# A change to a kernel

A Trainium2 kernel in Tile for eight cores. Each change is traced through the code before it is run; then its result is given, and at the end why.

## The inputs

From the reference program:

~~~python
kernel_name = 'mk_sandwich_d1_jaxref_r8_be3f50'
~~~

The reference program's inputs, by name, type and shape, before any split over the cores:

~~~text
L0_attn_x: bfloat16 [8, 1024, 128]
L0_attn_Wq: bfloat16 [512, 128]
L0_attn_Wk: bfloat16 [512, 128]
L0_attn_Wv: bfloat16 [512, 128]
L0_attn_Wo: bfloat16 [128, 512]
L0_ffn_router_prob: bfloat16 [4, 256, 4]
L0_ffn_norm_w: bfloat16 [128]
L0_ffn_norm_b: bfloat16 [128]
L0_ffn_q_w: bfloat16 [128, 128]
L0_ffn_q_b: bfloat16 [128]
L0_ffn_k_w: bfloat16 [128, 128]
L0_ffn_k_b: bfloat16 [128]
L0_ffn_v_w: bfloat16 [128, 128]
L0_ffn_v_b: bfloat16 [128]
L0_ffn_o_w: bfloat16 [128, 128]
L0_ffn_o_b: bfloat16 [128]
~~~

## The kernel

This version passes the check below. Parts that the changes do not touch are left out, as marked.

~~~python
import numpy as np
import ml_dtypes
from concourse import mybir
import concourse.bass as bass
from concourse.replica_groups import get_cc_xor_peer_info
F32 = mybir.dt.float32
BF = mybir.dt.bfloat16
ALU = mybir.AluOpType
ACTF = mybir.ActivationFunctionType
# ... lines 10 to 15 stand in the diff
C_END = C_CENTER + 512
def _consts():
    ident = np.eye(128, dtype=np.float32)
    perm = np.zeros((128, 128), np.float32)
    for j in range(128):
        perm[j ^ 8, j] = 1.0
    place = np.zeros((2, 128, 128), np.float32)
    for g in range(2):
        for h in range(4):
            for r in range(16):
                place[g, 64 * g + 16 * h + r, 32 * h + r] = 1.0
    hmask = np.zeros((128, 4), np.float32)
    for h in range(4):
        hmask[32 * h:32 * h + 32, h] = 1.0
    tri = np.zeros((128, 2, 64), np.float32)
    for a in range(2):
        for p in range(64):
            tri[: min(128, 2 * p + a + 1), a, p] = 1.0
    center = np.zeros((128, 4, 128), np.float32)
    for e in range(4):
        m = 128 >> e
        center[:m, e, :] = -1.0 / 128.0
        center[:m, e, :m] += np.eye(m)
    mats = np.concatenate([ident, perm, place[0], place[1], hmask, tri.reshape(128, 128),
                           center.reshape(128, 512)], axis=1)
    small = np.zeros((128, 8), np.float32)
    for e in range(4):
        small[: 128 >> e, e] = 1.0
    for h in range(4):
        small[32 * h + 16, 4] = 1.0
    small[:, 5] = -0.5
    d = np.arange(128) % 32
    inv = 1.0 / 10000.0 ** (2.0 * d / 64.0)
    ang = inv[:, None] * np.arange(1024)[None, :]
    sign = np.where((np.arange(128) % 64) < 32, -1.0, 1.0)[:, None]
    cos = np.cos(ang).reshape(128, 4, 1, 256)
# ... lines 52 to 58 stand in the diff
        self.ops, self.tile = [], None
    def alloc(self):
        self.tile = self.pool.tile(self.shape, self.dt, name=self.kind, tag=self.kind, bufs=self.bufs)
    def __getitem__(self, k):
        return self.tile[k]
class _Op:
    def __init__(self, engs, fn, ready, anchor, name):
        self.engs, self.fn, self.ready, self.anchor, self.name = engs, fn, ready, anchor, name
        self.preds, self.succs, self.bufs = {}, {}, []
        self.end = self.eng = None
UNITS = [(0, 0), (0, 1), (0, 2), (0, 3), (1, 0), (1, 1), (1, 2), (1, 3), (2, 0), (3, 0), (2, 1), (3, 1), (2, 2), (3, 2), (2, 3), (3, 3)]
ALL2 = [("2", e, g, [j]) for j in range(0, 8) for e, g in ((0, 0), (0, 1), (1, 0))]
ALL2 += [("2", 2, 0, [j, j + 1]) for j in (0, 2, 4, 6)]
ALL2 += [("2", 3, 0, [0, 1, 2, 3]), ("2", 3, 0, [4, 5, 6, 7])]
# ... lines 73 to 78 stand in the diff
class _Graph:
    def __init__(self):
        self.ops, self.writer, self.readers = [], {}, {}
    def op(self, engs, fn, r=(), w=(), ready=0.0, anchor=None, name=""):
        o = _Op(engs, fn, ready, anchor, name)
        for k in list(r) + list(w):
            b = k[0] if isinstance(k, tuple) else k
            if isinstance(b, _Buf) and b not in o.bufs:
                o.bufs.append(b)
                b.ops.append(o)
        for k in r:
            if k in self.writer:
                o.preds[self.writer[k]] = 1
            self.readers.setdefault(k, {})[o] = 1
        for k in w:
            if k in self.writer:
                o.preds[self.writer[k]] = 1
            o.preds.update(self.readers.get(k, {}))
            self.writer[k] = o
            self.readers[k] = {}
        o.preds.pop(o, None)
        for p in o.preds:
            p.succs[o] = 1
        self.ops.append(o)
        return o
    def schedule(self, horizon):
        ops = self.ops
        for o in reversed(ops):
            c = min(o.engs.values())
            lst = (o.anchor if o.anchor is not None else horizon) - (0.0 if o.anchor is not None else c)
# ... lines 109 to 111 left out
        free = {"P": 0.0, "A": 0.0, "V": 0.0, "G": 0.0, "D": 0.0}
        allocs = {}
        todo = list(ops)
# ... lines 115 to 118 left out
        while avail:
            best = {}
            for o in avail:
                slot = 0.0
                for b in o.bufs:
                    prev = allocs.setdefault(b.kind, [])
                    if b not in prev and len(prev) >= b.bufs:
                        slot = max([slot] + [99e9 if x.end is None else x.end + LAT[x.eng] for x in prev[-b.bufs].ops])
# ... lines 127 to 129 left out
                for e, c in o.engs.items():
                    t = max(o.ready, slot, free[e])
                    for p in o.preds:
                        t = max(t, p.end + (SELF[e] if p.eng == e else LAT[p.eng]))
                    if opt is None or t + c + BIAS[e] < opt[0] + opt[2] + BIAS[opt[1]]:
                        opt = (t, e, c)
                best.setdefault(opt[1], []).append((opt[0], o.lst, opt[2], o))
            assert best, [o.name or hex(id(o)) for o in avail]
            pick = None
            for e, cand in best.items():
                t0 = min(x[0] for x in cand)
                x = min((x for x in cand if x[0] <= t0 + 0.1), key=lambda x: (x[1], x[0]))
                if pick is None or x[0] < pick[1][0]:
                    pick = (e, x)
            e, (t, _, c, o) = pick
            o.eng, o.start, o.end = e, t, t + c
            free[e] = o.end
            o.new = [b for b in o.bufs if b not in allocs[b.kind]]
            for b in o.new:
                allocs[b.kind].append(b)
            order.append(o)
            avail.remove(o)
            for s in o.succs:
                npred[s] -= 1
                if not npred[s]:
                    avail.append(s)
        assert len(order) == len(ops), [o.name for o in ops if o.end is None][:20]
        return order
def kernel(tc, ins, outs):
# ... lines 159 to 184 stand in the diff
    ENG = {"A": A, "V": V, "G": G, "P": T, "D": SP}
    nosync = mybir.DependencyInfo(mybir.DependencyClass.NoSync, mybir.DependencyReason.DATA)
    graph = _Graph()
    op = graph.op
    def mm(shape, dt=F32):
        return _Buf("mm", ps_mm, 2, shape, dt)
    def wk(kind, shape, dt, bufs):
        return _Buf(kind, wp, bufs, shape, dt)
    def cA(n):
        return 0.05 + n * 0.000833
    def cV(n, rate=1, ptr=False):
        return (n / rate + (125 if ptr else 65)) / 960.0
    def cP(*ns):
        return sum(max(0.03, n / 2000.0) for n in ns)
    def copy(eng, o, i):
        if eng is A:
            A.copy(o, i)
        else:
            eng.tensor_copy(out=o, in_=i)
    def affine(eng, o, i, scale, bias):
        if eng is A:
            A.activation(o, i, ACTF.Identity, bias=bias, scale=1.0 if scale is None else scale)
        elif scale is None:
            eng.tensor_scalar(out=o, in0=i, scalar1=bias, scalar2=None, op0=ALU.add)
        else:
            eng.tensor_scalar(out=o, in0=i, scalar1=scale, scalar2=bias, op0=ALU.mult, op1=ALU.add)
    x_sb = cp.tile([128, 4, 2, 128], BF, name="x_sb")
    x_v = ins["L0_attn_x"][0].rearrange("(c p t) e -> c p (t e)", p=128, t=2)
    mats = cp.tile([128, C_END], BF, name="mats")
    w_nat = {n: cp.tile([128, 4, 128], BF, name="nat_" + n) for n in ("Wq", "Wk", "Wv")}
    def load_w(eng, n):
        eng.dma_start(out=w_nat[n][:].rearrange("p t e -> p (t e)"),
                      in_=ins["L0_attn_" + n][:, :].rearrange("(p t) e -> p (t e)", t=4))
    rope = cp.tile([128, 4, 2, 256], BF, name="rope")
    rope_dv = rope_d[:, :].rearrange("p (c k t) -> p c k t", c=4, k=2)
    wo_nat = cp.tile([128, 512], BF, name="nat_Wo")
    small = cp.tile([128, 8], F32, name="small")
    f_nat = cp.tile([128, 4, 128], BF, name="f_nat")
    cols = cp.tile([128, 5], BF, name="cols")
    SP.dma_start(out=x_sb[:, 0].rearrange("p t e -> p (t e)"), in_=x_v[0])
    A.dma_start(out=mats[:, 0:256], in_=mats_d[:, 0:256])
    load_w(SP, "Wq")
    load_w(A, "Wk")
    SP.dma_start(out=rope[:, 0:1], in_=rope_dv[:, 0:1])
    load_w(A, "Wv")
    A.dma_start(out=small[:], in_=small_d[:, :])
    SP.dma_start(out=mats[:, 256:C_END], in_=mats_d[:, 256:C_END])
    SP.dma_start(out=x_sb[:, 1].rearrange("p t e -> p (t e)"), in_=x_v[1])
    SP.dma_start(out=rope[:, 1:4], in_=rope_dv[:, 1:4])
    for c in range(2, 4):
        SP.dma_start(out=x_sb[:, c].rearrange("p t e -> p (t e)"), in_=x_v[c])
    SP.dma_start(out=wo_nat[:], in_=ins["L0_attn_Wo"][:, :])
    for i, n in enumerate(("q", "k", "v", "o")):
        SP.dma_start(out=f_nat[:, i, :], in_=ins[f"L0_ffn_{n}_w"][:, :])
    with nc.allow_non_contiguous_dma(reason="tiny bias vectors"):
        for i, n in enumerate(("norm_w", "norm_b", "q_b", "v_b", "o_b")):
            SP.dma_start(out=cols[:, i:i + 1], in_=ins["L0_ffn_" + n][:].unsqueeze(1))
    R_X = [2.5, 5.5, 7.5, 8.0]
    R_ID, R_W, R_ROPE, R_LATE = 3.0, {"Wq": 3.3, "Wk": 3.7, "Wv": 4.5}, [4.0, 7.0, 7.0, 7.0], 12.0
    ident = mats[:, C_IDENT:C_IDENT + 128]
    perm = mats[:, C_PERM:C_PERM + 128]
    place = [mats[:, C_PLACE:C_PLACE + 128], mats[:, C_PLACE + 128:C_PLACE + 256]]
    hmask = mats[:, C_HMASK:C_HMASK + 4]
    tri = mats[:, C_TRI:C_TRI + 128]
    center = mats[:, C_CENTER:C_CENTER + 512]
    expo_t = cp.tile([128, 1], F32, name="expo")
    expo = expo_t[:]
    NQ = 6
    qbd = [cp.tile([128, 2, 256], BF, name=f"qbd{k}") for k in range(NQ)]
    zeros = cp.tile([128, 512], BF, name="zeros")
    vaug = cp.tile([128, 8, 8, 65], BF, name="vaug")
    v2aug = cp.tile([128, 8, 8, 17], BF, name="v2aug")
    kT = [cp.tile([128, 1024], BF, name=f"kT{p}") for p in range(4)]
    k2T = cp.tile([128, 2, 1024], BF, name="k2T")
    negA = [cp.tile([128, 2, 128], BF, name=f"negA{i}") for i in range(2)]
    attn2 = [cp.tile([128, 2, 128], BF, name=f"attn2_{e}") for e in range(4)]
    recs = cp.tile([128, 64 + 30], F32, name="recs")
    ptl = [cp.tile([128, 2, 512], BF, name=f"ptl{i}") for i in range(3)]
    acc2 = ps_a2.tile([128, 30, 17], F32, name="acc2")
    warm = cp.tile([128, 8], F32, name="warm")
    def zero(t, pat):
# ... lines 266 to 271 stand in the diff
    op({"A": 1.4}, lambda e: A.activation(warm[:], zeros[:, 0:8], ACTF.Exp), r=["zeros"])
    op({"G": 0.3}, lambda e: G.memset(vaug[:, :, :, 64:65], 1.0), w=[("v", j) for j in range(8)])
    for i in range(3):
        op({"G": 0.3}, lambda e, i=i: G.memset(ptl[i][:, 1].rearrange("p (b t) -> p b t", b=4)[:, :, 0:64], 0.0),
           w=[("ptl", i)])
    op({"G": 0.3}, lambda e: G.memset(v2aug[:, :, :, 16:17], 1.0), w=[("v2", j) for j in range(8)])
    for i in range(2):
        op({"G": 0.14}, zero(negA[i], "p a t -> p (a t)"), w=[("negA", i)])
    for e_ in range(1, 4):
        op({"G": 0.14}, zero(attn2[e_], "p a t -> p (a t)"), w=[("attn2", e_)])
    op({"P": 0.45}, lambda e: T.matmul(acc2[:].rearrange("p a d -> p (a d)"), lhsT=zeros[:, 0:128], rhs=zeros[:, 0:510],
                                       start=True, stop=False, skip_group_check=True), r=["zeros"], w=["acc2"])
    def stats(src_key, src_fn, tag, centered=False):
        st, mv = wk("st" + tag, [128, 2, 6], F32, 2), wk("mv" + tag, [128, 2, 2], F32, 4)
        for a in range(2):
            op({"V": cV(128)}, lambda e, a=a: V.bn_stats(out=st[:, a, :], in_=src_fn(a)), r=[src_key], w=[st] if a == 0 else [(st, 1)])
        for a in range(2):
            op({"V": 0.075}, lambda e, a=a: V.bn_aggr(out=mv[:, a, :], in_=st[:, a, :]),
               r=[st, (st, 1)], w=[mv] if a == 0 else [(mv, 1)])
        return mv
    def rsqrt(src, tag, s1, s2, bufs=4):
        va, r = wk("va" + tag, [128, 2], F32, 2), wk("r" + tag, [128, 2], F32, bufs)
        if s2 is None:
            op({"V": 0.07}, lambda e: V.tensor_scalar(out=va[:], in0=src[:, :, 1], scalar1=s1, scalar2=None, op0=ALU.add),
               r=[src, (src, 1)], w=[va])
        else:
            op({"V": 0.07}, lambda e: V.tensor_scalar(out=va[:], in0=src[:, :, 1], scalar1=s1, scalar2=s2,
                                                      op0=ALU.mult, op1=ALU.add), r=[src, (src, 1)], w=[va])
        op({"G": 0.66}, lambda e: G.tensor_tensor(out=r[:], in0=va[:], in1=expo.to_broadcast([128, 2]), op=ALU.pow),
           r=[va, "expo"], w=[r])
        return r
    xnT = [cp.tile([128, 256], BF, name=f"xnT{c}") for c in range(4)]
    wT = {}
    def ln(c):
        xc = x_sb[:, c]
        op({"D": 0.0}, lambda e: None, w=[("x", c)], ready=R_X[c] - 2.2)
        mv = stats(("x", c), lambda a: xc[:, a, :], "x")
        r = rsqrt(mv, "x", EPS, None)
        xn = wk("xn", [128, 2, 128], BF, 2)
        for a in range(2):
            op({"V": 0.22, "G": 0.77}, lambda e, a=a: e.tensor_scalar(out=xn[:, a, :], in0=xc[:, a, :], scalar1=mv[:, a, 0:1],
                                                           scalar2=r[:, a:a + 1], op0=ALU.subtract, op1=ALU.mult),
               r=[("x", c), mv, (mv, 1), r], w=[xn] if a == 0 else [(xn, 1)])
        pt = mm([128, 2, 128], BF)
        def tr(e):
            for a in range(2):
                T.transpose(pt[:, a, :], xn[:, a, :], ident)
        op({"P": cP(128, 128)}, tr, r=[xn, (xn, 1)], w=[pt], ready=R_ID)
        op({"A": cA(256), "V": cV(256)}, lambda e: copy(e, xnT[c][:].rearrange("e (p a) -> e a p", a=2), pt[:]),
           r=[pt], w=[("xnT", c)], name=f"xnT{c}")
    def wt(name, variants):
        pt = _Buf("s", ps_s, 2, [128, 2, 4, 128], BF)
        for i, (idm, sfx) in enumerate(variants):
            def tr(e, i=i, idm=idm):
                for t in range(4):
                    T.transpose(pt[:, i, t, :], w_nat[name][:, t, :], idm)
            op({"P": 4 * 0.1}, tr, w=[(pt, i)], ready=max(R_ID, R_W[name]))
            w = wT[name + sfx] = cp.tile([128, 512], BF, name="T_" + name + sfx)
            op({"A": cA(512), "V": cV(512)}, lambda e, i=i, w=w: copy(
# ... lines 331 to 333 left out
    def swap_group(c, pg):
        qs, qw = (wk(n, [128, GROUP, 2, 256], BF, 6 // GROUP) for n in ("qs", "qw"))
        for i in range(GROUP):
            pa = mm([128, 2, 256])
            sl = slice(128 * (GROUP * pg + i), 128 * (GROUP * pg + i) + 128)
# ... lines 339 to 349 left out
    def qk(c, p):
        sl = slice(128 * p, 128 * p + 128)
        ta, tb = (wk(n, [128, 2, 256], BF, 4) for n in ("ta", "tb"))
        if c < ROT:
            for k, (sfx, t) in enumerate((("", ta), ("R", tb))):
                pa = mm([128, 2, 256])
# ... lines 356 to 360 left out
                op({"V": cV(512)}, lambda e, pa=pa, t=t, k=k: V.tensor_tensor(
                    out=t[:], in0=pa[:], in1=rope[:, c, k:k + 1, :].to_broadcast([128, 2, 256]), op=ALU.mult),
                   r=[pa], w=[t], ready=R_ROPE[c], name=f"rope{c}{p}")
# ... lines 364 to 368 left out
                op({"V": cV(512, 2), "G": 1.24}, lambda e, src=src, t=t, k=k: e.tensor_tensor(
                    out=t[:], in0=src[:, i], in1=rope[:, c, k:k + 1, :].to_broadcast([128, 2, 256]), op=ALU.mult),
                   r=[src, (src, i)], w=[t], ready=R_ROPE[c], name=f"rope{c}{p}")
        op({"V": cV(256, 2), "G": 0.62}, lambda e: e.tensor_tensor(
            out=kT[p][:, 256 * c:256 * c + 256], in0=ta[:, 1, :], in1=tb[:, 1, :], op=ALU.add), r=[ta, tb],
           w=[("k", c, p)])
        for b in range(2):
            rs = slice(64 * b, 64 * b + 64)
            op({"V": cV(256, 2), "G": 0.62}, lambda e, b=b, rs=rs: e.tensor_tensor(
                out=qbd[qix[c, p]][rs, b, :], in0=ta[rs, 0, :], in1=tb[rs, 0, :], op=ALU.add),
               r=[ta, tb], w=[("q", qix[c, p])] if b == 0 else [("qh", qix[c, p])])
    def vproj(c):
        for a in range(2):
            pv = mm([128, 8, 64])
# ... lines 383 to 387 left out
    woT = cp.tile([128, 4, 128], BF, name="woT")
    fT = cp.tile([128, 5, 128], BF, name="fT")
    owT = cp.tile([128, 4, 128], BF, name="owT")
    qbias = cp.tile([128, 2], F32, name="qbias")
    colf = cp.tile([128, 5], F32, name="colf")
    wseg = cp.tile([128, 3, 4], F32, name="wseg")
    obB = cp.tile([128, 128], BF, name="obB")
    def late():
        op({"D": 0.0}, lambda e: None, w=["late"], ready=R_LATE - 2.2)
        pt = mm([128, 4, 128])
# ... lines 398 to 419 left out
        op({"V": 0.07}, lambda e: V.tensor_copy(out=qbias[:], in_=pb[:]), r=[pb], w=["qbias"])
        op({"V": 0.07}, lambda e: V.tensor_copy(out=colf[:], in_=cols[:]), r=["late"], w=["colf"])
        for i in range(3):
            k = (0, 1, 3)[i]
            op({"V": 0.12}, lambda e, i=i, k=k: V.tensor_scalar(out=wseg[:, i, :], in0=small[:, 0:4], scalar1=colf[:, k:k + 1],
                                                           scalar2=None, op0=ALU.mult), r=["colf"], w=[("wseg", i)])
        op({"V": 0.1, "G": 0.3}, lambda e: e.tensor_copy(out=obB[:], in_=cols[:, 4:5].to_broadcast([128, 128])),
           r=["late"], w=["obB"])
    nlast = [0]
    def step1(c, p, jj, anchor, acc):
# ... lines 430 to 444 left out
        if last:
# ... lines 446 to 456 left out
            op({"V": cV(256, 2), "G": 0.6}, lambda e: e.tensor_tensor(out=lo, in0=lo, in1=mk, op=ALU.mult),
               w=[("ptl", i)])
            op({"V": cV(256, 2), "G": 0.6}, lambda e: e.tensor_tensor(out=hi, in0=hi, in1=mk, op=ALU.mult),
               w=[("ptlh", i)])
            rd = [("ptl", i), ("ptlh", i)]
            pt = t
        else:
            pt = wk("pt", [128, 2, 512], BF, 8)
            op({"A": cA(1024)}, lambda e: A.activation(pt[:], s[:], ACTF.Exp, scale=0.125), r=[s], w=[pt], anchor=anchor)
            rd = [pt]
        def pvf(e):
            first = None
            for u in range(2):
                j = jj + u
                for b in range(2):
                    for a in range(2):
# ... lines 473 to 475 left out
                        if j == 0:
                            if first is None:
                                first = m_
                            else:
                                tc.add_manual_dep(m_.ins, first.ins.name, nosync, reason="bank clear first")
        op({"P": 0.3}, pvf, r=rd + [("v", jj), ("v", jj + 1), "a1"], w=[acc], name=f"pv{c}{p}{jj}")
    def fin(c, p, acc):
        rec = recs[:, 16 * c + 4 * p:16 * c + 4 * p + 4]
        at = wk("at", [128, 4, 64], BF, 16)
        op({"V": 0.1}, lambda e: V.reciprocal(out=rec, in_=acc[:, :, 64]), r=[acc], w=[("rec", c, p)])
        op({"V": cV(256)}, lambda e: V.tensor_tensor(out=at[:], in0=acc[:, :, 0:64],
                                                     in1=rec.unsqueeze(2).to_broadcast([128, 4, 64]), op=ALU.mult),
           r=[acc, ("rec", c, p)], w=[at, "a1"])
        pt = mm([128, 2, 128], BF)
# ... lines 490 to 493 left out
        aT = wk(f"aT{p}", [128, 2, 128], BF, 4)
        op({"A": cA(256), "V": cV(256, 2)}, lambda e: copy(e, aT[:], pt[:]), r=[pt], w=[aT])
        return aT
    x1k, tck = {}, {}
    k0bd = cp.tile([128, 2, 4, 64], BF, name="k0bd")
    q2bd = {}
    def post(c, aTs):
        po = mm([128, 2, 128])
# ... lines 502 to 506 left out
        mv = stats(po, lambda a: po[:, a, :], "o")
        r = rsqrt(mv, "o", EPS, None)
        x1 = x1k[c] = cp.tile([128, 2, 128], F32, name=f"x1_{c}")
        for a in range(2):
            op({"V": 0.263}, lambda e, a=a: V.scalar_tensor_tensor(
                out=x1[:, a, :], in0=po[:, a, :], scalar=r[:, a:a + 1], in1=x_sb[:, c, a, :], op0=ALU.mult, op1=ALU.add),
               r=[po, r, ("x", c)], w=[("x1", c, a)])
        op({"V": 0.0}, lambda e: None, r=[("x1", c, 0), ("x1", c, 1)], w=[("x1", c)])
        mt = stats(("x1", c), lambda a: x1[:, a, :], "t")
        rz = rsqrt(mt, "z", 1.0 + EPS, EPS * EPS)
        z = wk("z", [128, 2, 128], BF, 2)
        for a in range(2):
            op({"V": 0.256}, lambda e, a=a: e.tensor_scalar(out=z[:, a, :], in0=x1[:, a, :], scalar1=mt[:, a, 0:1],
                                                            scalar2=rz[:, a:a + 1], op0=ALU.subtract, op1=ALU.mult),
               r=[("x1", c), mt, (mt, 1), rz], w=[z] if a == 0 else [(z, 1)])
        pz = mm([128, 2, 128], BF)
# ... lines 523 to 526 left out
        zT = wk("zT", [128, 256], BF, 4)
# ... lines 528 to 533 left out
            op({"V": 0.256, "G": 0.77}, lambda e, a=a: e.tensor_scalar(
                out=tc_[:, a, :], in0=x1[:, a, :], scalar1=mt[:, a, 0:1], scalar2=rt[:, a:a + 1], op0=ALU.subtract,
                op1=ALU.mult), r=[("x1", c), mt, (mt, 1), rt], w=[("tc", c, a)])
        nh = 8 >> c
# ... lines 538 to 545 left out
        pv = mm([128, 2, 8, 16])
# ... lines 547 to 553 left out
        if c == 0:
            for g in range(2):
                op({"G": 0.6}, lambda e, g=g: G.tensor_tensor(
                    out=k0bd[:, g], in0=k2T[:, g, 0:64].unsqueeze(1).to_broadcast([128, 4, 64]),
                    in1=hmask.unsqueeze(2).to_broadcast([128, 4, 64]), op=ALU.mult), r=[("k2", 0)], w=[("k0bd", g)])
        for g in range((nh + 3) // 4):
            pq, qp = mm([128, 256]), wk("qp", [128, 256], BF, 5)
            op({"P": cP(256)}, lambda e, pq=pq, g=g: T.matmul(pq[:], lhsT=fT[:, g, :], rhs=zT[:], start=True, stop=True),
               r=[zT, "fT"], w=[pq])
            op({"A": cA(256), "V": cV(256, 1, True)}, lambda e, pq=pq, qp=qp, g=g: affine(
                e, qp[:], pq[:], None, qbias[:, g:g + 1]), r=[pq, "qbias"], w=[qp])
            mx = wk("mx", [128, 2, 4], F32, 5)
            s0 = mm([128, 2, 4, 64])
            def s0f(e, s0=s0, qp=qp, g=g):
                for a in range(2):
                    T.matmul(s0[:, a, 0:hh, :].rearrange("p h k -> p (h k)"), lhsT=qp[:, 128 * a:128 * a + 128],
                             rhs=k0bd[:, g, 0:hh, :].rearrange("p h k -> p (h k)"), start=True, stop=True)
            op({"P": cP(64 * hh, 64 * hh)}, s0f, r=[qp, ("k0bd", g)], w=[s0])
            op({"V": cV(128 * hh)}, lambda e, s0=s0, mx=mx: V.tensor_reduce(
                out=mx[:, :, 0:hh], in_=s0[:, :, 0:hh, :], axis=AX.X, op=ALU.max), r=[s0], w=[mx])
            na = negA[g]
            op({"V": 0.07}, lambda e, mx=mx, na=na: V.tensor_scalar(
                out=na[:].rearrange("p a (h r) -> p a h r", h=4)[:, :, 0:hh, 16], in0=mx[:, :, 0:hh],
                scalar1=-1.0, scalar2=-SHIFT_SLACK, op0=ALU.mult, op1=ALU.add), r=[mx], w=[("negA", g)])
            pq2 = mm([128, 256])
            def qf(e, pq2=pq2, g=g, na=na):
                T.matmul(pq2[:], lhsT=fT[:, g, :], rhs=zT[:], start=True, stop=False, skip_group_check=True)
                for a in range(2):
                    T.matmul(pq2[:, 128 * a:128 * a + 128], lhsT=na[:, a, :], rhs=ident, start=False, stop=(a == 1),
                             skip_group_check=True)
            op({"P": cP(256, 128, 128)}, qf, r=[zT, "fT", ("negA", g)], w=[pq2])
            qb = q2bd[c, g] = cp.tile([128, hh, 256], BF, name=f"q2bd{c}_{g}")
            op({"V": cV(256 * hh, 1, True)}, lambda e, pq2=pq2, qb=qb, g=g: V.scalar_tensor_tensor(
                out=qb[:], in0=pq2[:].unsqueeze(1).to_broadcast([128, hh, 256]), scalar=qbias[:, g:g + 1],
                in1=hmask[:, 0:hh].unsqueeze(2).to_broadcast([128, hh, 256]), op0=ALU.add, op1=ALU.mult),
               r=[pq2, "qbias"], w=[("q2", c, g)], name=f"q2bd{c}{g}")
    abase = [0, 16, 24, 28]
    def step2(e_, g, js, anchor):
        nh = 8 >> e_
        hh = min(nh, 4)
        w = hh * 256
        tot = w * len(js)
        s = _Buf("s", ps_s, 2, [128, 2, 512], F32)
        pt = wk("pt", [128, 2, 512], BF, 8)
        def qkf(e):
            qv = q2bd[e_, g][:].rearrange("p h t -> p (h t)")
            sv = s[:].rearrange("p u t -> p (u t)")
            for i, j in enumerate(js):
                for n0 in range(0, w, 512):
                    n1 = min(n0 + 512, w)
                    T.matmul(sv[:, i * w + n0:i * w + n1], lhsT=k2T[:, g, 128 * j:128 * j + 128], rhs=qv[:, n0:n1],
                             start=True, stop=True, skip_group_check=True)
        op({"P": tot / 2000.0}, qkf, r=[("q2", e_, g)] + [("k2", j // 2) for j in js[::2]], w=[s])
        op({"A": cA(tot)}, lambda e: A.activation(pt[:].rearrange("p u t -> p (u t)")[:, 0:tot],
                                                  s[:].rearrange("p u t -> p (u t)")[:, 0:tot], ACTF.Exp,
                                                  scale=128.0 ** -0.5), r=[s], w=[pt], anchor=anchor)
        def pvf(e):
            pv = pt[:].rearrange("p u t -> p (u t)")
            for i, j in enumerate(js):
                for h in range(hh):
                    for a in range(2):
                        o0 = i * w + 256 * h + 128 * a
                        T.matmul(acc2[:, abase[e_] + a * nh + 4 * g + h, :], lhsT=pv[:, o0:o0 + 128],
# ... lines 617 to 629 stand in the diff
            in1=rec.rearrange("p (a h) -> p a h", a=2).unsqueeze(3).to_broadcast([128, 2, nh, 16]), op=ALU.mult),
           r=[("acc2", e_)], w=[("attn2", e_)])
        pt, aT = mm([128, 2, 128], BF), wk("a2T", [128, 2, 128], BF, 2)
        def tr(e):
            for a in range(2):
                T.transpose(pt[:, a, :], attn2[e_][:, a, :], ident)
        op({"P": cP(128, 128)}, tr, r=[("attn2", e_)], w=[pt])
        op({"A": cA(256), "V": cV(256, 1, True)}, lambda e: affine(e, aT[:], pt[:], None, wseg[:, 2, e_:e_ + 1]),
           r=[pt, ("wseg", 2)], w=[aT])
        po = mm([128, 2, 128])
        def of(e):
            for a in range(2):
                T.matmul(po[:, a, :], lhsT=obB[:], rhs=center[:, 128 * e_:128 * e_ + 128], start=True, stop=False)
                T.matmul(po[:, a, :], lhsT=aT[:, a, :], rhs=owT[:, e_, :], start=False, stop=True)
        op({"P": cP(128) * 4}, of, r=[aT, "obB", "owT"], w=[po])
        gt = wk("gt", [128, 2, 128], F32, 2)
        op({"V": cV(256)}, lambda e: V.tensor_tensor(out=gt[:], in0=po[:], in1=tck[e_][:], op=ALU.add),
           r=[po, ("tc", e_, 0), ("tc", e_, 1)], w=[gt])
        sq, va, r = wk("sqg", [128, 2], F32, 4), wk("vag", [128, 2], F32, 4), wk("rg", [128, 2], F32, 4)
        def sumsq(e, a):
            junk = wp.tile([128, 128], F32, name="junk")
            if e is A:
                A.activation(junk[:], gt[:, a, :], ACTF.Square, accum_out=sq[:, a:a + 1])
            else:
                V.scalar_tensor_tensor(out=junk[:], in0=gt[:, a, :], scalar=1.0, in1=gt[:, a, :], op0=ALU.mult,
                                       op1=ALU.mult, accum_out=sq[:, a:a + 1])
        for a in range(2):
            op({"V": 0.21, "A": 0.3}, lambda e, a=a: sumsq(e, a), r=[gt], w=[(sq, a)])
        op({"V": 0.07}, lambda e: V.tensor_scalar(out=va[:], in0=sq[:], scalar1=1.0 / 128.0, scalar2=EPS, op0=ALU.mult,
                                                  op1=ALU.add), r=[(sq, 0), (sq, 1)], w=[va])
        op({"G": 0.66}, lambda e: G.tensor_tensor(out=r[:], in0=va[:], in1=expo.to_broadcast([128, 2]), op=ALU.pow),
           r=[va, "expo"], w=[r])
        for a in range(2):
# ... lines 663 to 684 stand in the diff
    plan, queue, wait = [], [], []
    for i, (c, p) in enumerate(UNITS):
        for jj in range(0, 2 * c + 2, 2):
            plan.append(("1", c, p, jj))
            for k in list(wait):
                wait.remove(k)
                if k[0] > 1:
                    wait.append((k[0] - 1, k[1]))
                else:
                    d = k[1]
                    queue += [q for q in ALL2 if max(q[1], q[3][-1] // 2) == d]
            if RATE[c] and len(plan) % RATE[c] == 0 and len(queue) > RESERVE:
                plan.append(queue.pop(0))
        if all((c, p_) in UNITS[:i + 1] for p_ in range(4)):
            wait.append((LAG, c))
# ... lines 700 to 712 left out
                step2(q[1], q[2], q[3], when[repr(q)])
    for c, p in UNITS:
        if c and c not in seen:
            ln(c)
        qk(c, p)
        if not seen:
            wt("Wv", ((ident, ""),))
        if c not in seen:
            vproj(c)
        seen.add(c)
        acc = _Buf("a1", ps_a1, 1, [128, 4, 65], F32)
        for jj in range(0, 2 * c + 2, 2):
            step1(c, p, jj, when[repr(("1", c, p, jj))], acc)
        aTs[c, p] = fin(c, p, acc)
        if (c, p) == UNITS[2]:
# ... lines 728 to 736 stand in the diff
~~~

## The check

Each version is built for the chip and then run in the instruction-level simulator with its race detector on. The run must end, and the outputs must be finite and agree with the reference within bounds. A version can fail by a data race, a semaphore race, a deadlock, NaN or inf, wrong values, a read of memory that it has not written, or a refusal by the build. The simulator fills memory that was never written with NaN and refuses most reads of bytes that still belong to an earlier tile. Tile gives a tile its slot at its first write; tiles of one tag take their slots in the order in which the code first writes them, while other ready work may be reordered; a deadlock over slots is found when the kernel is built.

## Change 1, to the kernel above

~~~diff
--- before.py
+++ after.py
@@ -10,6 +10,7 @@
 AX = mybir.AxisListType
 EPS = 1e-5
 SHIFT_SLACK = 60.0 * 128.0 ** 0.5
+DEN_MIN, DEN_MAX = 1e-30, 1e30
 def input_shard_spec():
     return {"L0_attn_x": (("core_a", "core_b", "hbm"), None, None)}
 C_IDENT, C_PERM, C_PLACE, C_HMASK, C_TRI, C_CENTER = 0, 128, 256, 512, 516, 644
@@ -52,7 +53,11 @@
     sin = (np.sin(ang) * sign).reshape(128, 4, 1, 256)
     rope = np.concatenate([cos, sin], axis=2)
     bf = ml_dtypes.bfloat16
-    return mats.astype(bf), small.astype(np.float32), rope.astype(bf)
+    mask = np.zeros((128, 2, 256), np.float32)
+    for a in range(2):
+        for p in range(128):
+            mask[p, a, 2 * p + a + 1:] = -1e30
+    return mats.astype(bf), small.astype(np.float32), rope.astype(bf), mask.reshape(128, 512).astype(bf)
 class _Buf:
     def __init__(self, kind, pool, bufs, shape, dt):
         self.kind, self.pool, self.bufs, self.shape, self.dt = kind, pool, bufs, shape, dt
@@ -73,6 +78,7 @@
 LAG, RESERVE, RATE, T0, DT = 12, 8, (0, 6, 4, 3), 12.0, 0.8
 ROT = 1
 GROUP = 2
+XSEND = 62.0
 LAT = {"P": 0.22, "A": 0.2, "V": 0.16, "G": 0.14, "D": 1.9}
 BIAS = {"P": 0.0, "A": 0.3, "V": 0.6, "G": 0.0, "D": 0.0}
 SELF = {"P": 0.0, "A": 0.06, "V": 0.07, "G": 0.07, "D": 0.0}
@@ -159,26 +165,34 @@
     nc = tc.nc
     out = outs[0]
     PS = bass.MemoryType.PSUM
-    mats_np, small_np, rope_np = _consts()
+    mats_np, small_np, rope_np, mask_np = _consts()
     mats_d = nc.inline_tensor(mats_np, "k_mats")
     small_d = nc.inline_tensor(small_np, "k_small")
     rope_d = nc.inline_tensor(rope_np.reshape(128, 2048), "k_rope")
+    mask_d = nc.inline_tensor(mask_np, "k_mask")
     with (
         tc.tile_pool(name="const", bufs=1) as cp,
-        tc.tile_pool(name="work", bufs=2) as wp,
         tc.tile_pool(name="ps_s", bufs=2, space=PS) as ps_s,
         tc.tile_pool(name="ps_mm", bufs=2, space=PS) as ps_mm,
         tc.tile_pool(name="ps_a1", bufs=1, space=PS) as ps_a1,
         tc.tile_pool(name="ps_a2", bufs=1, space=PS) as ps_a2,
     ):
-        every = [cp.tile([128, 8, 256], BF, name=f"every{e}") for e in range(4)]
+        every = [cp.tile([128, 8, 258 if e == 3 else 256], BF, name=f"every{e}") for e in range(4)]
+        xall = cp.tile([128, 8, 1024], BF, name="xall")
+        bad = cp.tile([1, 1], mybir.dt.int32, name="bad")
         with (
-            tc.collective(replica_groups=[list(range(8))], shared_outs=[t[:] for t in every], sems=4) as cc,
+            tc.tile_pool(name="work", bufs=2) as wp,
+            tc.collective(replica_groups=[list(range(8))], shared_outs=[t[:] for t in every] + [xall[:]], sems=5) as cc,
             tc.manual_schedule(engines={mybir.EngineType.PE, mybir.EngineType.Activation, mybir.EngineType.DVE,
                                         mybir.EngineType.Pool}),
         ):
-            _program(tc, ins, out, (mats_d, small_d, rope_d), cp, wp, ps_s, ps_mm, ps_a1, ps_a2, every, cc)
-def _program(tc, ins, out, consts, cp, wp, ps_s, ps_mm, ps_a1, ps_a2, every, cc):
+            kept = _program(tc, ins, out, (mats_d, small_d, rope_d), cp, wp, ps_s, ps_mm, ps_a1, ps_a2, every, xall, bad,
+                            cc)
+        flag = nc.values_load(bad[0:1, 0:1], min_val=0, max_val=1)
+        with tc.If(flag > 0, preferred_fallthrough_block=False):
+            with tc.tile_pool(name="slow", bufs=1) as sp:
+                _true_max(tc, out, mask_d, sp, ps_s, ps_mm, xall, kept)
+def _program(tc, ins, out, consts, cp, wp, ps_s, ps_mm, ps_a1, ps_a2, every, xall, bad, cc):
     nc = tc.nc
     mats_d, small_d, rope_d = consts
     V, A, G, T, SP = nc.vector, nc.scalar, nc.gpsimd, nc.tensor, nc.sync
@@ -266,6 +280,9 @@
         return lambda e: e.memset(t[:].rearrange(pat).bitcast(F32), 0.0)
     qix = {(c, p): (4 * p + c) % NQ for c in range(4) for p in range(4)}
     op({"G": 0.1}, lambda e: G.memset(expo, -0.5), w=["expo"])
+    ones = cp.tile([128, 1], F32, name="ones")
+    op({"G": 0.1}, lambda e: G.memset(ones[:], 1.0), w=["ones"])
+    op({"G": 0.1}, lambda e: G.memset(bad[:], 0), w=["bad"])
     op({"V": 0.3}, zero(zeros, "p t -> p t"), w=["zeros"])
     for i in range(NQ):
         op({"V": 0.3, "G": 0.25}, zero(qbd[i], "p b t -> p (b t)"), w=[("q", i), ("qh", i)])
@@ -617,13 +634,15 @@
                                  rhs=v2aug[:, j, 4 * g + h, :], start=False, stop=(j == 7), skip_group_check=True)
         op({"P": 0.026 * tot / 128}, pvf, r=[pt, "acc2"] + [("v2", j) for j in js] + [("acc2", e_)])
     out_v = out[:, :, :].rearrange("r (c p a) e -> c p r (a e)", p=128, a=2)
-    stg = [cp.tile([128, 256], BF, name=f"stg{e}") for e in range(4)]
+    stg = [cp.tile([128, 258 if e == 3 else 256], BF, name=f"stg{e}") for e in range(4)]
     def seg(e_):
         nh = 8 >> e_
         n = 2 * nh
         ac = acc2[:, abase[e_]:abase[e_] + n, :]
         rec = recs[:, 64 + abase[e_]:64 + abase[e_] + n]
         op({"V": 0.1}, lambda e: V.reciprocal(out=rec, in_=ac[:, :, 16]), r=["acc2"], w=[("acc2", e_)])
+        if e_ == 3:
+            check()
         op({"V": cV(16 * n)}, lambda e: V.tensor_tensor(
             out=attn2[e_][:, :, 0:16 * nh].rearrange("p a (h d) -> p a h d", h=nh),
             in0=ac[:, :, 0:16].rearrange("p (a h) d -> p a h d", a=2),
@@ -663,22 +682,46 @@
             op({"V": 0.263}, lambda e, a=a: V.scalar_tensor_tensor(
                 out=stg[e_][:, 128 * a:128 * a + 128], in0=gt[:, a, :], scalar=r[:, a:a + 1], in1=x1k[e_][:, a, :],
                 op0=ALU.mult, op1=ALU.add), r=[gt, r, ("x1", e_)], w=[("stg", e_, a)])
-        def send(e):
-            for arm in tc.SwitchCoreId([mybir.EngineType.Pool, mybir.EngineType.SP], n=512):
-                r = arm.logical % 8
-                to = get_cc_xor_peer_info(arm.logical, r, node_id_4=arm.node_id_4) if r else None
-                cc.remote_dma(
-                    every[e_][:, r, :], stg[e_][:], remote_sem=cc.sems[e_],
-                    pid=to.peer_pid if r else arm.pa.pnc, routing_id=to.peer_routing_id if r else arm.pa.rid,
-                    dma_engine_mask=to.peer_dma_mask if r else 0xFFFF)
-                if r == 0:
-                    total = 16
-                    for q in range(1, 8):
-                        mask = get_cc_xor_peer_info(arm.logical + q, q, node_id_4=arm.node_id_4).peer_dma_mask
-                        total += bin(mask).count("1")
-                    cc.wait_inc(cc.sems[e_], total, acquire=[every[e_][:]])
-                    SP.dma_start(out=out_v[e_], in_=every[e_][:])
-        op({"G": 0.7}, send, r=[("stg", e_, 0), ("stg", e_, 1)], w=["bc"], anchor=t + 4.0 + 1.5 * e_)
+        op({"G": 0.7}, lambda e: sends(e_, every[e_], stg[e_][:]),
+           r=[("stg", e_, 0), ("stg", e_, 1)] + (["flag"] if e_ == 3 else []), w=["bc"], anchor=t + 4.0 + 1.5 * e_)
+    def arrivals(arm):
+        total = 16
+        for q in range(1, 8):
+            mask = get_cc_xor_peer_info(arm.logical + q, q, node_id_4=arm.node_id_4).peer_dma_mask
+            total += bin(mask).count("1")
+        return total
+    def sends(k, dst, src):
+        for arm in tc.SwitchCoreId([mybir.EngineType.Pool, mybir.EngineType.SP], n=512):
+            r = arm.logical % 8
+            to = get_cc_xor_peer_info(arm.logical, r, node_id_4=arm.node_id_4) if r else None
+            cc.remote_dma(
+                dst[:, r, :], src, remote_sem=cc.sems[k],
+                pid=to.peer_pid if r else arm.pa.pnc, routing_id=to.peer_routing_id if r else arm.pa.rid,
+                dma_engine_mask=to.peer_dma_mask if r else 0xFFFF)
+            if r == 0 and k < 4:
+                cc.wait_inc(cc.sems[k], arrivals(arm), acquire=[dst[:]])
+                SP.dma_start(out=out_v[k], in_=dst[:, :, 0:256])
+                if k == 3:
+                    low = cp.tile([1, 4], F32, name="low")
+                    src_, n = dst[0:1, :, 256], 4
+                    while n:
+                        G.tensor_tensor(out=low[:, 0:n], in0=src_[:, 0:n], in1=src_[:, n:2 * n], op=ALU.mult)
+                        src_, n = low, n // 2
+                    G.tensor_scalar(out=bad[:], in0=low[:, 0:1], scalar1=1.0, scalar2=None, op0=ALU.is_lt)
+                    cc.wait_inc(cc.sems[4], arrivals(arm), acquire=[xall[:]])
+    def check():
+        ind, cnt = cp.tile([128, 94], F32, name="ind"), cp.tile([128, 1], F32, name="cnt")
+        rd = [("rec", c, p) for c in range(4) for p in range(4)] + [("acc2", e_) for e_ in range(4)]
+        op({"G": 0.25, "V": 0.16}, lambda e: e.tensor_scalar(out=ind[:], in0=recs[:], scalar1=1.0 / DEN_MAX, scalar2=None,
+                                                             op0=ALU.is_ge), r=rd, w=["ind"])
+        op({"V": 0.17}, lambda e: V.scalar_tensor_tensor(out=ind[:], in0=recs[:], scalar=1.0 / DEN_MIN, in1=ind[:],
+                                                         op0=ALU.is_le, op1=ALU.mult, accum_out=cnt[:]),
+           r=rd + ["ind"], w=["cnt"])
+        pc = mm([1, 1])
+        op({"P": 0.1}, lambda e: T.matmul(pc[:], lhsT=cnt[:], rhs=ones[:], start=True, stop=True), r=["cnt", "ones"], w=[pc])
+        op({"V": 0.07}, lambda e: V.tensor_scalar(out=stg[3][0:1, 256:257], in0=pc[:], scalar1=128.0 * 94.0, scalar2=None,
+                                                  op0=ALU.is_equal), r=[pc, "flag0"], w=["flag"])
+    op({"G": 0.1}, lambda e: G.memset(stg[3][:, 256:258], 0.0), w=["flag0"])
     ln(0)
     wt("Wq", ((ident, ""), (perm, "R")))
     wt("Wk", ((ident, ""), (perm, "R")))
@@ -728,9 +771,168 @@
             late()
         if all((c, p_) in aTs for p_ in range(4)):
             stage2(c)
+    op({"G": 1.3}, lambda e: sends(4, xall, x_sb[:].rearrange("p c t e -> p (c t e)")),
+       r=[("x", c) for c in range(4)], w=["bc"], ready=XSEND, name="xsend")
     for e_ in range(4):
         seg(e_)
     for o in graph.schedule(t + 12.0):
         for b in o.new:
             b.alloc()
         o.fn(ENG[o.eng])
+    return dict(x=x_sb, rope=rope, ident=ident, hmask=hmask, center=center, small=small, expo=expo, wT=wT, woT=woT, fT=fT,
+                owT=owT, qbias=qbias, wseg=wseg, obB=obB, v=vaug, k2=k2T,
+                x1=[x1k[c] for c in range(4)], res=[tck[c] for c in range(4)])
+def _true_max(tc, out, mask_d, sp, ps_s, ps_mm, xall, k):
+    nc = tc.nc
+    V, A, G, T = nc.vector, nc.scalar, nc.gpsimd, nc.tensor
+    ident = k["ident"]
+    def sb(name, shape, dt=BF, bufs=1):
+        return sp.tile(shape, dt, name=name, tag=name, bufs=bufs)
+    def mm(shape, dt=F32):
+        return ps_mm.tile(shape, dt, name="mm", tag="mm", bufs=2)
+    def moments(src):
+        st, mv = sb("st", [128, 6], F32, 4), sb("mv", [128, 2], F32, 4)
+        V.bn_stats(out=st[:], in_=src)
+        V.bn_aggr(out=mv[:], in_=st[:])
+        return mv
+    def rsqrt(var, s1, s2):
+        va, r = sb("va", [128, 1], F32, 4), sb("r", [128, 1], F32, 4)
+        V.tensor_scalar(out=va[:], in0=var, scalar1=s1, scalar2=s2, op0=ALU.mult, op1=ALU.add)
+        G.tensor_tensor(out=r[:], in0=va[:], in1=k["expo"], op=ALU.pow)
+        return r
+    def probs(s, n, scale):
+        mx, den, rec = (sb(x, [128, 1], F32, 4) for x in ("mx", "den", "rec"))
+        V.tensor_reduce(out=mx[:], in_=s[:, 0:n], axis=AX.X, op=ALU.max)
+        V.tensor_scalar(out=mx[:], in0=mx[:], scalar1=-scale, scalar2=None, op0=ALU.mult)
+        p, pT = sb("p", [128, 1024], BF, 2), sb("pT", [128, 8, 128], BF, 2)
+        A.activation(p[:, 0:n], s[:, 0:n], ACTF.Exp, bias=mx[:], scale=scale, accum_out=den[:])
+        V.reciprocal(out=rec[:], in_=den[:])
+        pt = mm([128, 8, 128], BF)
+        for j in range(n // 128):
+            T.transpose(pt[:, j, :], p[:, 128 * j:128 * j + 128], ident)
+        V.tensor_copy(out=pT[:, 0:n // 128, :], in_=pt[:, 0:n // 128, :])
+        return pT, rec
+    def scores():
+        s = ps_s.tile([128, 2, 512], F32, name="s", tag="s", bufs=2)
+        return s[:].rearrange("p u t -> p (u t)")
+    mask = sb("mask", [128, 2, 256])
+    nc.sync.dma_start(out=mask[:].rearrange("p a t -> p (a t)"), in_=mask_d[:, :])
+    with tc.For_i(0, 8, 1) as b:
+        x = sb("x", [128, 4, 2, 128])
+        V.tensor_copy(out=x[:].rearrange("p c t e -> p (c t e)"), in_=xall[:, bass.ds(b, 1), :].rearrange("p o f -> p (o f)"))
+        xnT = sb("xnT", [128, 4, 256])
+        v = k["v"]
+        for c in range(4):
+            pt = mm([128, 2, 128], BF)
+            for a in range(2):
+                mv = moments(x[:, c, a, :])
+                r = rsqrt(mv[:, 1:2], 1.0, EPS)
+                xn = sb("xn", [128, 128], BF, 2)
+                V.tensor_scalar(out=xn[:], in0=x[:, c, a, :], scalar1=mv[:, 0:1], scalar2=r[:], op0=ALU.subtract, op1=ALU.mult)
+                T.transpose(pt[:, a, :], xn[:], ident)
+            V.tensor_copy(out=xnT[:, c, :].rearrange("e (p a) -> e a p", a=2), in_=pt[:])
+            for a in range(2):
+                pv = mm([128, 512])
+                T.matmul(pv[:], lhsT=xnT[:, c, 128 * a:128 * a + 128], rhs=k["wT"]["Wv"][:], start=True, stop=True)
+                A.copy(v[:, 2 * c + a, :, 0:64], pv[:].rearrange("p (h d) -> p h d", h=8))
+        at = sb("at", [128, 8, 512])
+        for p in range(4):
+            qkT = sb("qkT", [128, 2, 1024], BF, 2)
+            sl = slice(128 * p, 128 * p + 128)
+            for c in range(4):
+                rot = []
+                for i, sfx in enumerate(("", "R")):
+                    pa, t = mm([128, 2, 256]), sb("t" + sfx, [128, 2, 256], F32, 2)
+                    for u, n in enumerate(("Wq", "Wk")):
+                        T.matmul(pa[:, u, :], lhsT=k["wT"][n + sfx][:, sl], rhs=xnT[:, c, :], start=True, stop=True)
+                    V.tensor_tensor(out=t[:], in0=pa[:], in1=k["rope"][:, c, i:i + 1, :].to_broadcast([128, 2, 256]),
+                                    op=ALU.mult)
+                    rot.append(t)
+                V.tensor_tensor(out=qkT[:, :, 256 * c:256 * c + 256], in0=rot[0][:], in1=rot[1][:], op=ALU.add)
+            for h in range(2):
+                rs = slice(64 * h, 64 * h + 64)
+                for c in range(4):
+                    n = 256 * c + 256
+                    for a in range(2):
+                        s = scores()
+                        qv = qkT[rs, 0, 256 * c:256 * c + 256].rearrange("d (p a) -> d a p", a=2)[:, a, :]
+                        for n0 in range(0, n, 512):
+                            n1 = min(n, n0 + 512)
+                            T.matmul(s[:, n0:n1], lhsT=qv, rhs=qkT[rs, 1, n0:n1], start=True, stop=True)
+                        V.tensor_tensor(out=s[:, n - 256:n], in0=s[:, n - 256:n], in1=mask[:, a, :], op=ALU.add)
+                        pT, rec = probs(s, n, 0.125)
+                        po, h0 = mm([128, 64]), 128 * p + 64 * h
+                        for j in range(n // 128):
+                            T.matmul(po[:], lhsT=pT[:, j, :], rhs=v[:, j, 2 * p + h, 0:64], start=(j == 0), stop=(j == n // 128 - 1))
+                        V.tensor_scalar(out=at[:, 2 * c + a, h0:h0 + 64], in0=po[:], scalar1=rec[:], scalar2=None, op0=ALU.mult)
+        x1, res = k["x1"], k["res"]
+        q2, k2, v2 = sb("q2", [128, 2, 1024]), k["k2"], sb("v2", [128, 8, 128])
+        for c in range(4):
+            zT = sb("zT", [128, 256], BF, 2)
+            for a in range(2):
+                t = 2 * c + a
+                pt, aT = mm([128, 4, 128], BF), sb("aT", [128, 4, 128], BF, 2)
+                for p in range(4):
+                    T.transpose(pt[:, p, :], at[:, t, 128 * p:128 * p + 128], ident)
+                V.tensor_copy(out=aT[:], in_=pt[:])
+                po = mm([128, 128])
+                for p in range(4):
+                    T.matmul(po[:], lhsT=aT[:, p, :], rhs=k["woT"][:, p, :], start=(p == 0), stop=(p == 3))
+                mv = moments(po[:])
+                r = rsqrt(mv[:, 1:2], 1.0, EPS)
+                V.scalar_tensor_tensor(out=x1[t // 2][:, t % 2, :], in0=po[:], scalar=r[:], in1=x[:, c, a, :], op0=ALU.mult, op1=ALU.add)
+                mv = moments(x1[t // 2][:, t % 2, :])
+                r, rz = rsqrt(mv[:, 1:2], 1.0, EPS), rsqrt(mv[:, 1:2], 1.0 + EPS, EPS * EPS)
+                z = sb("z", [128, 128], BF, 2)
+                V.tensor_scalar(out=z[:], in0=x1[t // 2][:, t % 2, :], scalar1=mv[:, 0:1], scalar2=rz[:], op0=ALU.subtract, op1=ALU.mult)
+                V.tensor_scalar(out=res[t // 2][:, t % 2, :], in0=x1[t // 2][:, t % 2, :], scalar1=mv[:, 0:1], scalar2=r[:], op0=ALU.subtract,
+                                op1=ALU.mult)
+                pz = mm([128, 128], BF)
+                T.transpose(pz[:], z[:], ident)
+                V.tensor_scalar(out=zT[:, 128 * a:128 * a + 128], in0=pz[:], scalar1=k["wseg"][:, 0, c:c + 1],
+                                scalar2=k["wseg"][:, 1, c:c + 1], op0=ALU.mult, op1=ALU.add)
+                pv = mm([128, 128])
+                T.matmul(pv[:], lhsT=zT[:, 128 * a:128 * a + 128], rhs=k["fT"][:, 4, :], start=True, stop=True)
+                A.copy(v2[:, t, :], pv[:])
+            for g in range(2):
+                for dst, w, bias in ((q2, g, k["qbias"][:, g:g + 1]), (k2, 2 + g, None)):
+                    pq, cols = mm([128, 256]), slice(256 * c, 256 * c + 256)
+                    T.matmul(pq[:], lhsT=k["fT"][:, w, :], rhs=zT[:], start=True, stop=True)
+                    if bias is None:
+                        A.copy(dst[:, g, cols], pq[:])
+                    else:
+                        A.activation(dst[:, g, cols], pq[:], ACTF.Identity, bias=bias, scale=1.0)
+        y = sb("y", [128, 4, 2, 128])
+        for e in range(4):
+            nh = 8 >> e
+            for a in range(2):
+                t = 2 * e + a
+                at2 = sb("at2", [128, 128], BF, 2)
+                V.memset(at2[:], 0.0)
+                for h in range(nh):
+                    g, qm = h // 4, sb("qm", [128, 128], BF, 2)
+                    V.tensor_tensor(out=qm[:], in0=q2[:, g, 128 * t:128 * t + 128],
+                                    in1=k["hmask"][:, h % 4:h % 4 + 1].to_broadcast([128, 128]), op=ALU.mult)
+                    s = scores()
+                    for u in range(2):
+                        T.matmul(s[:, 512 * u:512 * u + 512], lhsT=qm[:], rhs=k2[:, g, 512 * u:512 * u + 512], start=True,
+                                 stop=True)
+                    pT, rec = probs(s, 1024, 128.0 ** -0.5)
+                    po = mm([128, 16])
+                    for j in range(8):
+                        T.matmul(po[:], lhsT=pT[:, j, :], rhs=v2[:, j, 16 * h:16 * h + 16], start=(j == 0), stop=(j == 7))
+                    V.tensor_scalar(out=at2[:, 16 * h:16 * h + 16], in0=po[:], scalar1=rec[:], scalar2=None, op0=ALU.mult)
+                pt, aT = mm([128, 128], BF), sb("a2T", [128, 128], BF, 2)
+                T.transpose(pt[:], at2[:], ident)
+                V.tensor_scalar(out=aT[:], in0=pt[:], scalar1=k["wseg"][:, 2, e:e + 1], scalar2=None, op0=ALU.add)
+                po = mm([128, 128])
+                T.matmul(po[:], lhsT=k["obB"][:], rhs=k["center"][:, 128 * e:128 * e + 128], start=True, stop=False)
+                T.matmul(po[:], lhsT=aT[:], rhs=k["owT"][:, e, :], start=False, stop=True)
+                gt, sq, junk = sb("gt", [128, 128], F32, 2), sb("sq", [128, 1], F32, 2), sb("junk", [128, 128], F32)
+                V.tensor_tensor(out=gt[:], in0=po[:], in1=res[t // 2][:, t % 2, :], op=ALU.add)
+                V.scalar_tensor_tensor(out=junk[:], in0=gt[:], scalar=1.0, in1=gt[:], op0=ALU.mult, op1=ALU.mult,
+                                       accum_out=sq[:])
+                r = rsqrt(sq[:], 1.0 / 128.0, EPS)
+                V.scalar_tensor_tensor(out=y[:, e, a, :], in0=gt[:], scalar=r[:], in1=x1[t // 2][:, t % 2, :], op0=ALU.mult, op1=ALU.add)
+        nc.sync.dma_start(out=out[bass.ds(b, 1), :, :].rearrange("r (c p a) e -> p (r c) (a e)", p=128, a=2),
+                          in_=y[:].rearrange("p c a e -> p c (a e)"))
~~~

### Trace

1. Hunks in order.
 - `DEN_MIN, DEN_MAX` are new constants.
 - `_consts` returns a fourth array, `mask`.
 - `XSEND = 62.0` is new.
 - `kernel`: `every[3]` grows to 258 columns; `xall` (16 KiB per partition) and `bad` (int32) are new; there are five shared outputs and `sems=5`; `work` opens after `const` and closes with the collective; a `tc.If` on `bad` follows.
 - `ones` and the `bad` memset are added.
 - `stg[3]` has 258 columns; `seg(3)` calls `check()`.
 - `send` becomes `sends(k, dst, src)`, with a reduction into `low` and a wait on `cc.sems[4]`.
 - `check` uses `ind`, `cnt`, one `mm` PSUM tile and the keys `flag0`, `flag`.
 - An `xsend` op is created before the segments.
 - `_true_max` is a slow path with pool `slow` and PSUM tags `s`, `mm`.

2. Does `recs` hold NaN where `check` reads all of it? `fin` writes `16*c+4*p` for four columns: c=0,p=0 gives 0..3; c=1,p=2 gives 24..27; c=3,p=3 gives 60..63. `seg` writes 64+abase: 16, 8, 4 and 2 columns, ending at 64+28+2=94. The tile has 94 columns. The reads carry all sixteen `("rec", c, p)` keys and the four `("acc2", e_)` keys, and `check()` stands after the last reciprocal in `seg(3)`. Every column is written first.

3. Is the flag normally 1? `ind` is recs >= 1e-30, then `(recs <= 1e30) * ind`, summed per partition to 94. The fp32 matmul against `ones` sums 128 partitions: 12032 = `128.0 * 94.0`, small integers, so the equality is exact. The second attention subtracts the maximum over the first 64 keys plus `SHIFT_SLACK`; after the scale that is 60, so each denominator is at least about e^-60 = 9e-27, with a bf16 rounding of the shift changing it by a few tenths in the exponent. Its reciprocal is about 1e26, under 1e30. The lower bound needs a denominator above 1e30, which ordinary drawn inputs do not approach. The flag is 1 and the slow path is not taken.

4. Who writes `stg[3][:, 256:258]`? The Pool memset writes zeros under `flag0`; the comparison writes `[0:1, 256:257]`, reading `flag0`; `sends(3)` reads `flag`. All 516 bytes of each row are written before the send: columns 0..255 by the two `("stg", 3, a)` ops, the rest by the memset. Destination `every[3][:, r, :]` is 258 columns as well. The output copy takes `dst[:, :, 0:256]`, which matches `out_v[k]` of [128, 8, 256].

5. The product. `dst[0:1, :, 256]` is eight values. n=4: low[0:4] = v[0:4]*v[4:8]. n=2: low[0:2] *= low[2:4]. n=1: low[0:1] *= low[1:2]. n becomes 0 and the loop ends. `is_lt 1.0` gives 0 when all eight flags are 1. All operands are SBUF, so Pool may touch them. The Trainium skill (GPSIMD Engine Reference) warns that consecutive Pool instructions are no barrier between different Q7 cores; here each access is partition 0, owned by one core, and the framework tracks the tile dependencies. The read follows `cc.wait_inc(..., acquire=[dst[:]])`.

6. Who has `bad` on the other seven cores? The arm's rewrite of `bad` runs only for `r == 0`; elsewhere `G.memset(bad[:], 0)` supplies the value. On core 0 the same Pool engine rewrites it later. `values_load` comes after the collective closes. No unwritten read.

7. Can the wait on `sems[4]` precede its increments for ever? `xsend` writes "bc" and is created before the segments; each `sends` op writes "bc" too, so the order is xsend, 0, 1, 2, 3 on Pool of every core. Core 0's wait sits in call 3, after its own x send; the others send x without waiting for core 0's results. With `k == 4` no wait is issued in xsend. The total is 16 plus the seven masks' bits, the same formula as before, each semaphore waited once. `sems=5` covers index 4. Does one semaphore serve two transfers? No: indices 0..3 are segments, 4 is x. No cycle and no shared count.

8. Is `x_sb` landed before xsend? Its reads list all four `("x", c)` keys, and the DMA writes of `x_sb` are tracked. `xall[:, r, :]` is 1024 columns, equal to 4*2*128.

9. `low` is allocated inside an arm. With `n=512`, several arms may have `r == 0`, so the one-slot tag could be taken repeatedly. Each use is finished by Pool itself before the next in trace order, so no later instruction is needed for a release. How arms are lowered is not printed; no fault follows from the printed lines.

10. PSUM. `mm([1,1])` in `check` takes the existing tag and goes through `schedule` with its slot test. Pools: `s` 2 slots of 2 banks, `mm` 2, `a1` 1, `a2` 1 = 8 banks, unchanged. In the slow path the largest `mm` tile, [128, 8, 128] bf16, is 2 KiB: one bank.

11. SBUF. The new standing space is about 17 KiB; constants total roughly 115 KiB and `work` roughly 60, clear of 208. `slow` (about 50 KiB) opens after `work` closes.

12. The slow path must still build. Scores: `qkT[rs, ...]` puts both operands on the same 64 partitions; the outputs for n=256, 512, 768, 1024 are cut at 512, one bank each. The mask add has one PSUM input. `probs` reads scores in PSUM, gives ScalarE a [128,1] bias, and transposes bf16 into a bf16 tile. `G.tensor_tensor` in `rsqrt` uses SBUF only. At most two `mm` tiles are needed at once: `pt` is copied before `po` is first written, and in the first loop `pt` alone spans the two transposes. Is a tag with few buffers overrun? `mv`, `va`, `r` have four, and `r` with `rz` need two; `t` and `tR` have two each, consumed in the same trip. `wT` has keys Wq, WqR, Wk, WkR, Wv from the `wt` calls. `x1k` and `tck` tiles are indexed 0..3; the allocation of `tck` is left out, though `seg` reads `tck[e_]` for every e_.

13. Row tiles: h=0 and h=1 use rows 0 and 64. The Trainium skill (PSUM) names a collision for different row tiles writing one bank; here `s` alternates slots, and a slot is rewritten only after `probs` has read its earlier scores, so the two writes are separated by a wait.

14. `out` is written by the arm's DMA and again in the slow path; both are tracked writes of one tensor, and the second is not executed with flag 0. The rearrangement `p (r c) (a e)` has r=1 and matches `y` of [128, 4, 256].

15. Weighing: no printed line produces a failure. The riskiest new access is core 0's read of `dst[0:1, :, 256]` and of `xall`; `cc.wait_inc` with `acquire` closes it, and the "bc" key fixes the send order. The remaining risk is in builder handling of the conditional, the arms and the dynamic loop. The forecast is a pass.

Verdict before the run: it passes the check (chance of passing: 72 in 100).

### Result

The version passed the check.

## Why change 1 passed

A near version read memory that it had not written, or went out of bounds:

~~~text
concourse.bass_interp.WorkerFailure: Worker process crashed during simulation: 1 (exit code 1), 2 (exit code 1), 3 (exit code 1), 4 (exit code 1), 5 (exit code 1), 6 (exit code 1), 7 (exit code 1), 8 (exit code 1)
Worker 1 raised RuntimeError: Attempt to read data for sbuf tensor recs_176 (id: 43) accessed memory that's partially uninitialized
(The other workers' errors are in this exception's `raised`, and on stderr.)
~~~

From that version to this one:

~~~diff
--- before.py
+++ after.py
@@ -642,4 +642,6 @@
         rec = recs[:, 64 + abase[e_]:64 + abase[e_] + n]
         op({"V": 0.1}, lambda e: V.reciprocal(out=rec, in_=ac[:, :, 16]), r=["acc2"], w=[("acc2", e_)])
+        if e_ == 3:
+            check()
         op({"V": cV(16 * n)}, lambda e: V.tensor_tensor(
             out=attn2[e_][:, :, 0:16 * nh].rearrange("p a (h d) -> p a h d", h=nh),
@@ -773,6 +775,4 @@
        r=[("x", c) for c in range(4)], w=["bc"], ready=XSEND, name="xsend")
     for e_ in range(4):
-        if e_ == 3:
-            check()
         seg(e_)
     for o in graph.schedule(t + 12.0):
~~~

The easiest place to break is the whole-tile read of `recs` in `check`: `in0=recs[:]` takes all 94 columns, and the last two are written only by the reciprocal of segment 3, `out=rec` with `rec = recs[:, 64 + abase[e_]:64 + abase[e_] + n]`, which for `e_` = 3 is columns 92 and 93.

For a read key, `_Graph.op` adds an edge only `if k in self.writer`, so a read key orders the op only behind writers already created. In the passing version `check()` stands after `seg(3)` creates the op with `w=[("acc2", e_)]`. The reciprocal therefore becomes a predecessor and is issued first.

In the near version `check()` was called before `seg(3)`. At that time segment 3's reciprocal did not exist, so `("acc2", 3)` could not stand for it; nothing held the two `recs` reads behind it. When it was created, its write of that key went through `o.preds.update(self.readers.get(k, {}))`, which held it behind both reads. They were issued with columns 92 and 93 unwritten, which fits "partially uninitialized" on `recs_176`. The message does not name the instruction; the `is_ge` and `is_le` ops are the only printed reads that take columns 92 and 93 ahead of that reciprocal, and `is_ge` comes first, because `is_le` reads `ind`. Tile orders by the order of the trace, so it cannot make a read wait for a later write. The rule comes from the printed `op` code, and the checker's refusal from the message.

On a chip. No chip run of this version is shown, and a pass in the simulator leaves that open.

The trace in hindsight. Step 2 decided it: it recounts to 94 columns and notes that `check()` stands after the last reciprocal. It did not spell out that a read key makes edges only to writers already created.

Step 7 treats core 0's wait on `sems[4]` as something that runs in call 3. Only its declaration stands there: a default `cc.wait_inc` executes nothing and holds no engine. Among what waits are this core's later accesses to the acquired buffer, here the slow path's copy out of `xall`, and the end of the kernel, where every announced count is waited for. The step's conclusion, no cycle and no shared count, stands.

Step 11's "roughly 115 KiB" and "about 50 KiB" are estimates. Step 9 rested on a guess about the arms, and step 12 on the left-out allocation of `tck`. The pass settles that the build accepts the conditional, arms and loop; it does not show the slow path's values.

To carry over. When a kernel's own dependency graph links a read only to writers already registered, check that an added whole-tile read is created after the op that writes the tile's last columns, not merely that it lists their keys.
